# Reordering of the expert phase's row gathers and scatters on the Pool queue, the first block's hi/lo split on VectorE, and the last index chunk and second softmax of the routing phase

A Trainium2 kernel in raw Bass, reviewed for correctness before it was run.

## The reference

~~~python
import numpy as np
import jax
import jax.numpy as jnp
def _softmax(x, axis=-1):
    return jax.nn.softmax(x, axis=axis)
def _gelu(x):
    return jax.nn.gelu(x, approximate=True)
def _silu(x):
    return jax.nn.silu(x)
def _sigmoid(x):
    return jax.nn.sigmoid(x)
def _layernorm(x, axis=-1, eps=1e-05):
    m = jnp.mean(x, axis=axis, keepdims=True)
    v = jnp.var(x, axis=axis, keepdims=True)
    return (x - m) / jnp.sqrt(v + eps)
def _scatter_add(tgt, idx, src, axis=0):
    return tgt.at[idx].add(src)
def _segment_sum(src, seg, n):
    return jax.ops.segment_sum(src, seg, n)
kernel_name = 'mk_adaln_d1_jaxref_r4_f38356'
def setup_inputs(seed: int=0):
    np.random.seed(seed)
    _w = jnp.asarray
    def _L0_attn_setup():
        import jax, jax.numpy as jnp
        import numpy as np
        HEADS = 16
        DIM_HEAD = 64
        SCALE = DIM_HEAD ** (-0.5)
        key = jax.random.key(seed)
        k1, k2, k3 = jax.random.split(key, 3)
        B, N, D = (4, 1024, 256)
        inner = HEADS * DIM_HEAD
        x = jax.random.normal(k1, (B, N, D), dtype=jnp.float32)
        w_qkv = jax.random.normal(k2, (D, 3 * inner), dtype=jnp.float32) * D ** (-0.5)
        w_out = jax.random.normal(k3, (inner, D), dtype=jnp.float32) * inner ** (-0.5)
        b_out = jnp.zeros((D,), dtype=jnp.float32)
        return {'x': x, 'w_qkv': w_qkv, 'w_out': w_out, 'b_out': b_out}
    _L0_attn_in = _L0_attn_setup()
    def _L0_ffn_setup():
        import jax, jax.numpy as jnp
        import numpy as np
        B, S, F, E, K = (4, 256, 256, 8, 2)
        H = 4 * F
        key = jax.random.key(seed)
        ks = jax.random.split(key, 7)
        def xavier(k, shape):
            fan_in, fan_out = (shape[-2], shape[-1])
            scale = jnp.sqrt(6.0 / (fan_in + fan_out))
            return jax.random.uniform(k, shape, jnp.float32, -scale, scale)
        return {'x': jax.random.normal(ks[0], (B, S, F), jnp.float32), 'Wg': xavier(ks[1], (F, E)), 'bg': jnp.zeros((E,), jnp.float32), 'W1': xavier(ks[2], (E, F, H)), 'b1': jnp.zeros((E, H), jnp.float32), 'W2': xavier(ks[3], (E, H, F)), 'b2': jnp.zeros((E, F), jnp.float32)}
    _L0_ffn_in = _L0_ffn_setup()
    _L0_c = _w((lambda *s: np.random.randn(*s).astype(np.float32) * 0.05)(1, 256))
    _L0_wmod = _w((lambda *s: np.random.randn(*s).astype(np.float32) * 0.05)(256, 6 * 256) * 256 ** (-0.5))
    _d = {'L0_attn_x': _L0_attn_in['x'], 'L0_attn_w_qkv': _L0_attn_in['w_qkv'], 'L0_attn_w_out': _L0_attn_in['w_out'], 'L0_attn_b_out': _L0_attn_in['b_out'], 'L0_ffn_Wg': _L0_ffn_in['Wg'], 'L0_ffn_bg': _L0_ffn_in['bg'], 'L0_ffn_W1': _L0_ffn_in['W1'], 'L0_ffn_b1': _L0_ffn_in['b1'], 'L0_ffn_W2': _L0_ffn_in['W2'], 'L0_ffn_b2': _L0_ffn_in['b2'], 'L0_c': _L0_c, 'L0_wmod': _L0_wmod}
    _x0 = _d['L0_attn_x']
    _d['L0_attn_x'] = jax.random.normal(jax.random.fold_in(jax.random.key(seed), 1), (1, 4096, 256), dtype=_x0.dtype)
    del _x0
    return _d
def reference(L0_attn_x, L0_attn_w_qkv, L0_attn_w_out, L0_attn_b_out, L0_ffn_Wg, L0_ffn_bg, L0_ffn_W1, L0_ffn_b1, L0_ffn_W2, L0_ffn_b2, L0_c, L0_wmod):
    def _L0_attn_ref(x, w_qkv, w_out, b_out):
        import jax, jax.numpy as jnp
        import numpy as np
        HEADS = 16
        DIM_HEAD = 64
        SCALE = DIM_HEAD ** (-0.5)
        B, N, D = x.shape
        inner = HEADS * DIM_HEAD
        qkv = x @ w_qkv
        q, k, v = jnp.split(qkv, 3, axis=-1)
        def to_heads(t):
            return t.reshape(B, N, HEADS, DIM_HEAD).transpose(0, 2, 1, 3)
        q, k, v = (to_heads(q), to_heads(k), to_heads(v))
        q = jax.nn.softmax(q * SCALE, axis=-1)
        k = jax.nn.softmax(k, axis=-2)
        context = jnp.einsum('bhnd,bhne->bhde', q, k)
        out = jnp.einsum('bhde,bhnd->bhne', context, v)
        out = out.transpose(0, 2, 1, 3).reshape(B, N, inner)
        return out @ w_out + b_out
    def _L0_ffn_ref(x, Wg, bg, W1, b1, W2, b2):
        import jax, jax.numpy as jnp
        import numpy as np
        B, S, F, E, K = (4, 256, 256, 8, 2)
        H = 4 * F
        gate_probs = jax.nn.softmax(x @ Wg + bg, axis=-1)
        k = K
        _, top_idx = jax.lax.top_k(gate_probs, k)
        expert_mask = jax.nn.one_hot(top_idx, gate_probs.shape[-1], dtype=gate_probs.dtype).sum(-2)
        selected = gate_probs * expert_mask
        selected = selected / (selected.sum(-1, keepdims=True) + 1e-08)
        h = jax.nn.gelu(jnp.einsum('bsf,efh->bseh', x, W1) + b1)
        expert_out = jnp.einsum('bseh,ehf->bsef', h, W2) + b2[None, None]
        return jnp.einsum('bsef,bse->bsf', expert_out, selected)
    x = L0_attn_x
    mod = (_silu(L0_c) @ L0_wmod).reshape(L0_c.shape[0], 6, 1, -1)
    sa, ca, ga, sb, cb, gb = (mod[:, 0], mod[:, 1], mod[:, 2], mod[:, 3], mod[:, 4], mod[:, 5])
    ga = (2 * (ga >= 0) - 1) * jnp.maximum(jnp.abs(ga), 0.25)
    gb = (2 * (gb >= 0) - 1) * jnp.maximum(jnp.abs(gb), 0.25)
    h = _layernorm(x, axis=-1) * (1 + ca) + sa
    x = x + ga * _L0_attn_ref(h, L0_attn_w_qkv, L0_attn_w_out, L0_attn_b_out)
    h = _layernorm(x, axis=-1) * (1 + cb) + sb
    x = x + gb * _L0_ffn_ref(h, L0_ffn_Wg, L0_ffn_bg, L0_ffn_W1, L0_ffn_b1, L0_ffn_W2, L0_ffn_b2)
    return x
_drawn_inputs = setup_inputs
def setup_inputs(seed=0):
    import zlib
    import numpy as np
    out = dict(_drawn_inputs(seed))
    spreads = {'L0_attn_b_out': (0.0, 0.32),
     'L0_ffn_bg': (0.0, 0.504),
     'L0_ffn_b1': (0.0, 0.512),
     'L0_ffn_b2': (0.0, 0.417)}
    factors = {}
    for name, (base, spread) in spreads.items():
        noise = np.random.default_rng([zlib.crc32(name.encode()), seed]).standard_normal(out[name].shape)
        drawn = base * np.exp(spread * noise) if base else spread * noise
        out[name] = jnp.asarray(drawn.astype(out[name].dtype))
    for name, factor in factors.items():
        out[name] = (out[name] * factor).astype(out[name].dtype)
    return out
~~~

## The kernel before

This version passed the check below.

Parts that the change does not touch are left out, as marked.

~~~python
from contextlib import ExitStack
import concourse.bass as bass
from concourse import mybir
F32 = mybir.dt.float32
F32R = mybir.dt.float32r
BF16 = mybir.dt.bfloat16
F16 = mybir.dt.float16
I32 = mybir.dt.int32
ALU = mybir.AluOpType
ACT = mybir.ActivationFunctionType
AX = mybir.AxisListType.X
P = 128
N = 4096
D = 256
C = D // P
HD = 1024
J = HD // P
DH = 64
TILES = N // P
HALF = N // 2
WHOLE = 12582912.0
ST = 4
SBN = TILES // ST
STOK = ST * P
E = 8
FH = 1024
M = FH // P
GT = 16
GROUPS = TILES // GT
PAIRS = TILES // 2
CH = 4
CHUNKS = TILES // CH
GCH = GT // CH
HB = 3
KR = 4
BT = 384
BI = BT // P
COLS = N // P
META = E + 2
ROW = D + META
MAXB = 128
UNITS = 5
EPS = 1e-5
SCALE = DH ** -0.5
BIG = 3.0e38
# ... lines 46 to 67 left out
def adaln_block(nc, x, w_qkv, w_out, b_out, Wg, bg, W1, b1, W2, b2, cvec, wmod, out):
    ctx = ExitStack()
    with ctx:
        def sb(name, shape, dt, stack=ctx, side=None):
            return stack.enter_context(nc.sbuf_tensor(name, shape, dt, side=side))
        def sem(name):
            return ctx.enter_context(nc.semaphore(name))
        ps = ctx.enter_context(nc.psum_tensor("ps", [P, 8, 512], F32))
# ... lines 76 to 203 left out
        xrows = nc.dram_tensor("xrows", [N + BT, ROW], F32).ap()
# ... lines 205 to 310 left out
        FOUR = 4
        ONE = 1
        THREE = 3
        DMA3 = 48
        CONSTS = 8
        IOTAS = 5
        KT, TR, CX = 4, 6, 7
        LN_OF = (0, 1, 1, 2, 2, 3, 3, 3)
        KN = SBN * J
        LAST = KN - J
        AT, IX, RT, LG = 0, 3, 4, 6
        AHEAD = 3
        RK0 = GT * E
        MA, MB, MG, MW = 4, 5, 4, 6
# ... lines 325 to 353 left out
        def block_counter(eng, name):
            reg = eng.alloc_register(name)
            eng.reg_mov(reg, 0)
            return reg
        def now(eng, reg):
            return eng.snap(reg, min_val=0, max_val=MAXB)
        block = ctx.enter_context(nc.Block())
        @block.sync
        def _(sp):
# ... lines 363 to 371 left out
            for i in range(2):
                col = slice(i * 512, (i + 1) * 512)
                sp.dma_start(wqk_raw[:, :, col], wqk_t[:, :, col]).then_inc(s_wq[i], 16)
            for s in (1, 2):
                sp.dma_start(x_all[:, s * ST:(s + 1) * ST, :], x_t[:, s * ST:(s + 1) * ST, :]).then_inc(s_x[s], 16)
# ... lines 377 to 393 left out
            def store_x1(c):
                sp.wait_ge(s_x1, (c + 1) * CH)
                sp.dma_start(out_t[:, c * CH:(c + 1) * CH, :], x_all[:, c * CH:(c + 1) * CH, :]).then_inc(s_xo[c], 16)
            xrows_t = xrows[0:N, :].rearrange("(t p) d -> p t d", p=P)
            def store_rows(c):
                sp.wait_ge(s_x1, (c + 1) * CH)
                sp.dma_start(xrows_t[:, c * CH:(c + 1) * CH, 0:D], x_all[:, c * CH:(c + 1) * CH, :]).then_inc(s_xr, 16)
            def store_weights(g):
                sp.wait_ge(s_wts, g + 1)
# ... lines 403 to 425 left out
        def _(pool):
# ... lines 427 to 442 left out
            def w_low_k(c):
                pool.wait_ge(s_whqk, 2 * C + c + 1)
                pool.tensor_tensor(wqk_lo[:, c, HD:2 * HD], wqk_raw[:, c, HD:2 * HD], wqk_hi[:, c, HD:2 * HD].bitcast(F32), ALU.subtract).then_inc(s_wlk, 1)
            for c in range(C):
                w_low_k(c)
            def h_lo(s, c):
                pool.wait_ge(s_hhi, s * C + (c + 1))
                pool.tensor_tensor(h_q[:, s % HB, 1, c, :], h_all[:, c, s * STOK:(s + 1) * STOK], h_q[:, s % HB, 0, c, :].bitcast(F32), ALU.subtract).then_inc(s_hlo, 1)
            def q_norm(s, i):
                pool.wait_ge(s_qr, s * ST + (i + 1))
# ... lines 453 to 469 left out
            pool.iota(iota_lo[:, :], pattern=[[1, P]], base=0, channel_multiplier=0,
                      allow_small_or_imprecise_dtypes=True).then_inc(s_iota, 1)
            pool.iota(iota_hi[:, :], pattern=[[1, E * COLS]], base=0, channel_multiplier=0,
                      allow_small_or_imprecise_dtypes=True).then_inc(s_iota, 1)
            pool.iota(place_of[:, :, :], pattern=[[0, E], [P, COLS]], base=0, channel_multiplier=1,
                      allow_small_or_imprecise_dtypes=True).then_inc(s_iota, 1)
            pool.iota(pad_row[:, :].rearrange("p (a b) -> p a b", b=BI), pattern=[[0, E * COLS // BI + 1], [P, BI]], base=HALF,
                      channel_multiplier=1, allow_small_or_imprecise_dtypes=True).then_inc(s_iota, 1)
            pool.wait_ge(s_whi, 2)
            pool.tensor_tensor(w1_lo[0][:, :, :], w1_raw[:, :, :], w1_hi[0][:, :, :].bitcast(F32), ALU.subtract)
            pool.wait_ge(s_whi, 4)
            pool.tensor_tensor(w2_lo[0][:, :, :], w2_raw[:, :, :], w2_hi[0][:, :, :].bitcast(F32), ALU.subtract).then_inc(s_wlo, 1)
            pool.wait_ge(s_pad, 1)
            for i in range(BI):
                pool.dma_start(out[N + i * P:N + (i + 1) * P, :], pad[:, i, 0:D]).then_inc(s_added, 16)
            for c in range(CHUNKS):
                pool.wait_ge(s_xo[c], 16)
            pool.wait_ge(s_xr, 16 * (BI + CHUNKS + GROUPS))
            pool.wait_ge(s_idxr, 1)
            for i in range(BI):
                pool.indirect_dma_start(listed[:, i, :], None, xrows[:, :],
                                        bass.IndirectOffsetOnAxis(ap=ids[:, i:i + 1], axis=0)).then_inc(s_row0[i], 16)
            pool.wait_ge(s_counts, 1)
            numbers = block_numbers(pool, "pool")
            pool.wait_ge(s_meta, 1 + ONE)
            pool.wait_ge(s_bt, BI)
            for i in range(BI):
                pool.indirect_dma_start(listed[:, i, :], None, xrows[:, :],
                                        bass.IndirectOffsetOnAxis(ap=ids[:, BI + i:BI + i + 1], axis=0)).then_inc(s_rows if i < 2 else s_third, 16)
            pool.wait_ge(s_idxr, 2)
            g = block_counter(pool, "g_pool")
            def take_ids(ahead_col, n, col, size):
                pool.wait_ge(s_added, now(pool, u) * 16 + DMA3)
                pool.sem_inc(s_turn_pool, 1)
                pool.tensor_copy(y_id[:, 0:size], ids[:, bass.ds(col, size)]).then_inc(s_yid, 1)
                pool.wait_ge(s_meta, n + ONE)
                pool.sem_inc(s_turn_pool, 1)
                pool.tensor_copy(gid[:, :], ids[:, bass.ds(ahead_col, BI)]).then_inc(s_gid, 1)
            def gather(n, rows):
                pool.wait_ge(s_gid, n - 1)
                pool.wait_ge(s_bt, n + BI - 1)
                pool.sem_inc(s_turn_pool, 1)
                for i in range(rows):
                    pool.indirect_dma_start(listed[:, i, :], None, xrows[:, :],
                                            bass.IndirectOffsetOnAxis(ap=gid[:, i:i + 1], axis=0)).then_inc(s_rows if i < 2 else s_third, 16)
            def scatter(gv, size):
                pool.wait_ge(s_yid, gv + 1)
                for i in range(size):
                    pool.wait_ge(s_y, gv * 3 + (i + 1 + THREE))
                    pool.sem_inc(s_turn_pool, 1)
                    pool.indirect_dma_start(out[:, :], bass.IndirectOffsetOnAxis(ap=y_id[:, i:i + 1], axis=0),
                                            y[:, i if size == 3 else BI + i, :], None, compute_op=ALU.add).then_inc(s_added, 16)
                pool.reg_add(u, u, size)
            at = pool.alloc_register("at_pool")
            u = block_counter(pool, "u_pool")
            v = block_counter(pool, "v_pool")
            to = pool.alloc_register("to_pool")
            def expert(e, par, three, two, last):
                nb = three + two
                pool.reg_mov(to, e * COLS)
                def ahead(j):
                    over = j // nb
                    col = e * COLS + 2 * j + three
                    if last:
                        pool.reg_mov(at, col * (1 - over))
                    else:
                        pool.reg_mov(at, col + over * (COLS - 2 * nb - three) + j // (nb + 1))
                    return pool.snap(at, min_val=0, max_val=E * COLS - 1)
                with pool.Fori(0, three) as b:
                    gv = now(pool, g)
                    take_ids(ahead(b + 2), gv + 2, pool.snap(to, min_val=0, max_val=E * COLS - 3), 3)
                    gather(gv + 2, BI)
                    scatter(gv, 3)
                    pool.reg_add(v, v, 1)
                    pool.reg_add(to, to, 3)
                    pool.reg_add(g, g, 1)
                with pool.Fori(0, two) as b:
                    gv = now(pool, g)
                    take_ids(ahead(three + b + 2), gv + 2, pool.snap(to, min_val=0, max_val=E * COLS - 2), 2)
                    gather(gv + 2, 2 if last else BI)
                    scatter(gv, 2)
                    if not last:
                        pool.reg_add(v, v, 1)
                    pool.reg_add(to, to, 2)
                    pool.reg_add(g, g, 1)
            experts(pool, numbers, expert)
            pool.wait_ge(s_added, now(pool, u) * 16 + DMA3)
            pool.wait_ge(s_rows, now(pool, g) * 32 + 32)
            pool.wait_ge(s_third, now(pool, v) * 16 + 16)
            pool.sem_inc(s_done, 1)
        @block.scalar
        def _(act):
            act.sem_inc(s_gelu, FOUR)
            def h_hi(s, c):
                act.wait_ge(s_xt, s * C + (c + 1))
                if c == 0 and s >= HB:
                    act.wait_ge(s_kt, (s - HB + 1) * J)
                    after(act, s_hlo, (s - HB) * C)
                bank = xt_bank(s, c)
                hi = act.activation(h_q[:, s % HB, 0, c, :], ps[:, bank, :], ACT.Identity, bias=modc[:, 0, c:c + 1],
                                    scale=modc[:, 1, c:c + 1])
                if s == 0:
                    hi.then_inc(s_hhi, 1)
                    return
                act.activation(h_all[:, c, s * STOK:(s + 1) * STOK], ps[:, bank, :], ACT.Identity, bias=modc[:, 0, c:c + 1],
                               scale=modc[:, 1, c:c + 1]).then_inc(s_hhi, 1)
# ... lines 576 to 601 left out
            def w_high(half, c):
                col = slice(half * 512, (half + 1) * 512)
                act.activation(wqk_hi[:, c, col], wqk_raw[:, c, col], ACT.Copy).then_inc(s_whqk, 1)
            act.wait_ge(s_wq[0], 16)
            w_high(0, 0)
# ... lines 607 to 625 left out
            for n in range(KN):
# ... lines 627 to 636 left out
                if j % 2 == 0:
                    if j and s + 1 < SBN:
                        q_e(s + 1, j // 2 - 1)
                    elif not j:
                        q_e(s, ST - 1)
                if s == SBN - 1 and j in (6, 7):
                    half = j - 6
                    act.wait_ge(s_wvT, half + 1)
# ... lines 645 to 650 left out
            def w_part(par, n):
                if n < 2:
                    act.activation(w1_hi[par][:, n, :], w1_raw[:, n, :], ACT.Copy).then_inc(s_whi, 1)
                else:
                    m = slice((n - 2) * 4, (n - 2) * 4 + 4)
                    act.activation(w2_hi[par][:, m, :], w2_raw[:, m, :], ACT.Copy).then_inc(s_whi, 1)
            def copy_T(q):
                act.wait_ge(s_rT, q + 1)
                after(act, s_lg, q - 1)
                act.activation(x1T[:, q % 2, :], ps[:, RT + q % 2, :], ACT.Copy).then_inc(s_rTc, 1)
            def soft(g):
                act.wait_ge(s_lgs, g + 1)
                act.activation(probs[:, :, :], logit[:, :, :], ACT.Exp).then_inc(s_pe, 1)
            def lo_hot(c, ks=range(2)):
# ... lines 665 to 667 left out
                for k in ks:
                    for i in range(CH):
                        act.activation(at_lo[:, cc, k, i, :], iota_lo[:, :], ACT.Abs, scale=-1.0, bias=spot_lo[:, g, k, cc * CH + i:cc * CH + i + 1]).then_inc(s_abs, 1)
                act.wait_ge(s_abs, (c * 2 + len(ks)) * CH)
                one = at_lo[:, cc, 0:len(ks), :, :].rearrange("p k i c -> p (k i c)")
                act.activation(one, one, ACT.Relu, scale=-1.0, bias=1.0).then_inc(s_loA, 1)
            act.wait_ge(s_const, CONSTS)
            act.wait_ge(s_iota, IOTAS)
            for q in range(PAIRS):
                copy_T(q)
                if 2 <= q < 6:
                    if q == 2:
                        act.wait_ge(s_w1raw, 16)
                    if q == 4:
                        act.wait_ge(s_w2raw, 16)
                    w_part(0, q - 2)
                if q == 9:
                    soft(0)
                if q == 14:
                    lo_hot(0)
            lo_hot(1)
            lo_hot(2)
            soft(1)
            lo_hot(3)
            for c in range(GCH, CHUNKS - 1):
                lo_hot(c)
            lo_hot(CHUNKS - 1, range(1))
            act.wait_ge(s_const, CONSTS)
            act.activation(silu_t[:, 0:1], mean_w[:, 0:1], ACT.Gelu_apprx_tanh)
            act.wait_ge(s_counts, 1)
            numbers = block_numbers(act, "act")
            g = block_counter(act, "g_act")
            def block_full(n, cols):
                act.wait_ge(s_bt, n + BI)
                for c in range(C):
                    act.activation(xT_full[:, c, 0:cols], ps[:, XTB + c, 0:cols], ACT.Identity,
                                   bias=modc[:, 2, c:c + 1], scale=modc[:, 3, c:c + 1]).then_inc(s_bfull, 1)
            for i in range(BI):
                act.wait_ge(s_bt, i + 1)
                for c in range(C):
                    act.activation(xT_full[:, c, i * P:(i + 1) * P], ps[:, XT0[i] + c, 0:P], ACT.Identity,
                                   bias=modc[:, 2, c:c + 1], scale=modc[:, 3, c:c + 1]).then_inc(s_bfull, 1)
            w = block_counter(act, "w_act")
            def expert(e, par, three, two, last):
                def rows_block(size, parts):
                    T = size * P
                    gv = now(act, g)
                    if parts:
                        act.wait_ge(s_wlo, now(act, w) + ONE)
                        act.sem_inc(s_turn_act, 1)
                        act.wait_ge(s_w1raw, (e + 2) * 16)
                        w_part(1 - par, 0)
                        w_part(1 - par, 1)
                    for k in range(M // 2):
                        act.wait_ge(s_f1, gv * 4 + (k + 1))
                        for m in (2 * k, 2 * k + 1):
                            src = ps[:, k, (m % 2) * T:(m % 2 + 1) * T] if size == 2 else ps[:, m % 4, 0:T]
                            ins = act.activation(hid[:, m, 0:T], src, ACT.Gelu_apprx_tanh, bias=b1_col[:, e, m:m + 1])
                        ins.then_inc(s_gelu, 1)
                        act.wait_ge(s_gelu, gv * 4 + (k + 1 + FOUR))
                        m = slice(2 * k, 2 * k + 2)
                        act.activation(hid_hi[:, m, 0:T], hid[:, m, 0:T], ACT.Copy).then_inc(s_hidhi, 1)
                    if parts:
                        act.wait_ge(s_w2raw, (e + 2) * 16)
                        w_part(1 - par, 2)
                        w_part(1 - par, 3)
                        act.reg_add(w, w, 1)
                    block_full(gv + 1, 2 * P if last and size == 2 else BT)
                    act.reg_add(g, g, 1)
                with act.Fori(0, three) as b:
                    rows_block(3, not last)
                with act.Fori(0, two) as b:
# ... lines 740 to 742 left out
        def _(dve):
            chain = Link(dve, s_dve)
            link = chain.link
            dve.sem_inc(s_y, THREE)
            dve.sem_inc(s_hid, FOUR)
            dve.sem_inc(s_meta, ONE)
            def first_root(r, v, i):
                link(dve.tensor_scalar(i, v.bitcast(I32), 1, None, ALU.logical_shift_right))
# ... lines 751 to 783 left out
            def q_a(s, i):
# ... lines 785 to 790 left out
                dve.tensor_tensor(q_exp[:, i % 2, :].rearrange("p (h d) -> p h d", d=DH), q,
                                  bc(q_max[:, i % 2, :], 2, [P, 2 * J, DH]), ALU.subtract).then_inc(s_qs, 1)
            def q_b(s, i):
                dve.wait_ge(s_qe, s * ST + (i + 1))
                link(dve.tensor_reduce(q_sum[:, i % 2, :], q_exp[:, i % 2, :].rearrange("p (h d) -> p h d", d=DH), AX, ALU.add))
                dve.reciprocal(q_rec[:, i % 2, :], q_sum[:, i % 2, :]).then_inc(s_qr, 1)
            def w_low(n):
                dve.wait_ge(s_whqk, n + 1)
                col = slice((n // C) * 512, (n // C + 1) * 512)
                dve.tensor_tensor(wqk_lo[:, n % C, col], wqk_raw[:, n % C, col], wqk_hi[:, n % C, col].bitcast(F32), ALU.subtract).then_inc(s_wlqk, 1)
            def h_0(c):
                dve.wait_ge(s_hhi, c + 1)
                link(dve.tensor_scalar(h_all[:, c, 0:STOK], ps[:, xt_bank(0, c), :], modc[:, 1, c:c + 1], modc[:, 0, c:c + 1], ALU.mult, ALU.add))
                dve.tensor_tensor(h_q[:, 0, 1, c, :], h_all[:, c, 0:STOK], h_q[:, 0, 0, c, :].bitcast(F32), ALU.subtract).then_inc(s_hlo0, 1)
            dve.wait_ge(s_cT, 1)
            dve.tensor_copy(b1_col[:, :, :].rearrange("p e m -> p (e m)"), ps[:, 0, 64:128])
# ... lines 807 to 885 left out
            def acc(n):
                s, j = divmod(n, J)
                dve.wait_ge(s_ctx, n - n % 2 + 2 if paired(n) else n + 1)
                dve.wait_ge(s_al, n + 1)
                after(dve, s_acc, n - J + 1)
# ... lines 891 to 930 left out
            dve.wait_ge(s_wgm, 1)
            dve.tensor_tensor(wg_mod[:, :, :], wg_mod[:, :, :], bc(ps[:, MW, E:2 * E], 1, [P, C, E]), ALU.subtract).then_inc(s_bgr, 1)
            dve.wait_ge(s_bgr, 1)
            dve.wait_ge(s_fold, 1)
# ... lines 935 to 967 left out
            def scale(g):
# ... lines 969 to 973 left out
                link(dve.tensor_reduce(red[:, :], logit[:, :, :], AX, ALU.max))
                dve.tensor_tensor(logit[:, :, :], logit[:, :, :], bc(red[:, :], 2, shape), ALU.subtract).then_inc(s_lgs, 1)
                dve.wait_ge(s_lgs, g + 1)
            def first(g):
# ... lines 978 to 998 left out
            def place(g):
# ... lines 1000 to 1005 left out
                link(dve.tensor_scalar(spot_t[:, :, :], spot_k[:, :, :], 1.0 / P, -0.5 * (P - 1) / P, ALU.mult, ALU.add))
                link(dve.tensor_scalar(spot_hi[:, g, :, :], spot_t[:, :, :], WHOLE, WHOLE, ALU.add, ALU.subtract))
                dve.scalar_tensor_tensor(spot_lo[:, g, :, :], spot_hi[:, g, :, :], -float(P), spot_k[:, :, :], ALU.mult, ALU.add).then_inc(s_lohi, 1)
                dve.wait_ge(s_lohi, g + 1)
            def count_blocks():
# ... lines 1011 to 1019 left out
                dve.tensor_scalar(narrow[:, :], units[:, :], 1, None, ALU.arith_shift_right).then_inc(s_counts, 1)
            def hi_hot(c, ks=range(2)):
                g, cc = divmod(c, GCH)
                after(dve, s_idx, c - GCH + 1)
                for k in ks:
                    for i in range(CH):
                        last = dve.tensor_scalar(at_hi[:, cc, k, i, :], iota_hi[:, :], spot_hi[:, g, k, cc * CH + i:cc * CH + i + 1],
                                                 token_of[:, c * CH + i:c * CH + i + 1], ALU.is_equal, ALU.mult)
                    last.then_inc(s_hiD, 1)
            def lo_hot(c, k):
                g, cc = divmod(c, GCH)
                after(dve, s_idx, c - GCH + 1)
                for i in range(CH):
                    last = dve.tensor_scalar(at_lo[:, cc, k, i, :], iota_lo[:, :], spot_lo[:, g, k, cc * CH + i:cc * CH + i + 1], None, ALU.is_equal)
                last.then_inc(s_loD, 1)
            dve.wait_ge(s_bo, TILES)
            dve.wait_ge(s_const, CONSTS)
            dve.wait_ge(s_iota, IOTAS)
            for q in range(PAIRS):
# ... lines 1039 to 1047 left out
                    second(0)
                if q == 12:
                    weigh(0)
                if q == 13:
                    place(0)
                if q == 14:
                    hi_hot(0)
                if q == 15:
                    hi_hot(1)
            spread(1)
            root(1)
            scale(1)
            first(1)
            second(1)
            weigh(1)
            hi_hot(2, (0,))
            place(1)
            hi_hot(2, (1,))
            for c in range(GCH - 1, CHUNKS - 1):
                hi_hot(c)
            lo_hot(CHUNKS - 1, 1)
            hi_hot(CHUNKS - 1)
            link(dve.tensor_tensor(counts_f[:, :], list_next[:, :], list_start[:, :], ALU.subtract))
            link(dve.tensor_tensor(place_of[:, :, :], place_of[:, :, :], bc(counts_f[:, :], 2, [P, E, COLS]), ALU.is_ge))
            link(dve.tensor_tensor(pad_t[:, :], place_of[:, :, :].rearrange("p e c -> p (e c)"), pad_row[:, 0:E * COLS], ALU.mult))
            dve.tensor_scalar(ids[:, E * COLS:E * COLS + BI - 1], pad_row[:, E * COLS:E * COLS + BI - 1], float(HALF), None, ALU.add)
            dve.wait_ge(s_idx, CHUNKS)
            for cols in (slice(0, 2 * BI), slice(2 * BI, E * COLS)):
                dve.scalar_tensor_tensor(ids[:, cols], ps[:, IX, cols], float(HALF), pad_t[:, cols], ALU.add, ALU.add).then_inc(s_idxr, 1)
            count_blocks()
            dve.wait_ge(s_counts, 1)
            numbers = block_numbers(dve, "dve")
            g = block_counter(dve, "g_dve")
            chain.enter(dve.alloc_register("dve_chain"))
            def block_parts(n, cols):
                for c in range(C):
                    dve.wait_ge(s_bfull, n * C + ((BI - 1) * C + c + 1))
                    link(dve.tensor_copy(xT_hi[:, c, 0:cols], xT_full[:, c, 0:cols]))
                    last = dve.tensor_tensor(xT_lo[:, c, 0:cols], xT_full[:, c, 0:cols], xT_hi[:, c, 0:cols].bitcast(F32), ALU.subtract)
                last.then_inc(s_blo, 1)
            def normalize(i):
                return dve.tensor_scalar(listed[:, i, 0:D], listed[:, i, 0:D], listed[:, i, D + E:D + E + 1],
                                         listed[:, i, D + E + 1:D + E + 2], ALU.mult, ALU.add)
            def take(n, units_):
                dve.wait_ge(s_rows, n * 32)
                if units_ == BI:
                    dve.wait_ge(s_third, n * 16)
                dve.tensor_copy(y_next[:, 0:units_, :], listed[:, 0:units_, D:D + E]).then_inc(s_meta, 1)
                normalize(0)
                normalize(1).then_inc(s_norm, 1 if units_ == BI else 2)
            def take_third():
                normalize(2).then_inc(s_norm, 1)
            for i in range(BI):
                dve.wait_ge(s_row0[i], 16)
                normalize(i).then_inc(s_norm, 1)
            dve.tensor_copy(y_next[:, :, :], listed[:, :, D:D + E]).then_inc(s_meta, 1)
            for i in range(BI):
                r = slice(i * P, (i + 1) * P)
                for c in range(C):
                    dve.wait_ge(s_bfull, i * C + (c + 1))
                    link(dve.tensor_copy(xT_hi[:, c, r], xT_full[:, c, r]))
                    last = dve.tensor_tensor(xT_lo[:, c, r], xT_full[:, c, r], xT_hi[:, c, r].bitcast(F32), ALU.subtract)
            last.then_inc(s_blo, 1)
            chain.end()
            dve.wait_ge(s_b2, 16)
            w = block_counter(dve, "w_dve")
            u = block_counter(dve, "u_dve")
            wide_u = block_counter(dve, "wide_u_dve")
            narrow_u = block_counter(dve, "narrow_u_dve")
            def expert(e, par, three, two, last_expert):
                def w_low_part(n):
                    dve.wait_ge(s_whi, now(dve, w) * 4 + (n + 1 + FOUR))
                    if n < 2:
                        return dve.tensor_tensor(w1_lo[1 - par][:, n, :], w1_raw[:, n, :], w1_hi[1 - par][:, n, :].bitcast(F32), ALU.subtract)
                    m = slice((n - 2) * 4, (n - 2) * 4 + 4)
                    return dve.tensor_tensor(w2_lo[1 - par][:, m, :], w2_raw[:, m, :], w2_hi[1 - par][:, m, :].bitcast(F32), ALU.subtract)
                def rows_block(size, parts):
                    T = size * P
                    ahead = 2 if last_expert and size == 2 else BI
                    chain.begin()
                    gv = now(dve, g)
                    dve.wait_ge(s_meta, gv + (1 + ONE))
                    dve.wait_ge(s_y, gv * 3 + THREE)
                    link(dve.tensor_copy(y_w[:, :, :], y_next[:, :, :]))
# ... lines 1132 to 1134 left out
                    for k in range(M // 2):
                        if k == 2:
                            take(gv + 1, ahead)
                        if k == 3 and ahead == BI:
                            take_third()
                        dve.wait_ge(s_hidhi, gv * 4 + (k + 1))
                        m = slice(2 * k, 2 * k + 2)
                        dve.tensor_tensor(hid_lo[:, m, 0:T], hid[:, m, 0:T], hid_hi[:, m, 0:T].bitcast(F32), ALU.subtract).then_inc(s_hid, 1)
                    if parts:
                        w_low_part(2)
                    block_parts(gv + 1, ahead * P)
                    dve.wait_ge(s_added, now(dve, wide_u if size == 3 else narrow_u) * 16 + DMA3)
                    def rows_out(i):
                        dve.wait_ge(s_f2, gv * 3 + (i + 1 + THREE))
                        bank = Y2 if i == 2 else Y0 + i
                        slot = i if size == 3 else BI + i
                        link(dve.tensor_tensor(y[:, slot, :], ps[:, bank, 0:D], b2_bc[:, e, :], ALU.add))
                        dve.scalar_tensor_tensor(y[:, slot, :], y[:, slot, :], y_w[:, i, e:e + 1], gates[:, 1, :], ALU.mult, ALU.mult).then_inc(s_y, 1 if i < size - 1 else BI - i)
                    rows_out(0)
                    if parts:
                        w_low_part(3).then_inc(s_wlo, 1)
                        dve.reg_add(w, w, 1)
                    for i in range(1, size):
                        rows_out(i)
                    chain.end()
                    dve.reg_add(g, g, 1)
                    dve.reg_add(u, u, size)
                    dve.reg_mov(wide_u if size == 3 else narrow_u, u)
                with dve.Fori(0, three) as b:
                    rows_block(3, not last_expert)
                if not last_expert:
# ... lines 1166 to 1170 left out
        def _(pe):
            pe.sem_inc(s_f2, THREE)
            pe.wait_ge(s_const, 1)
            pe.wait_ge(s_c, 32)
            pe.transpose(ps[:, 0, 0:C], c_rows[:, :], ident[0:C, 0:C])
            pe.transpose(ps[:, 0, 64:64 + E * M], b1_rows[:, :], ident[0:E * M, 0:E * M]).then_inc(s_cT, 1)
            def modulation(bank, ks):
                for n, k in enumerate(ks):
                    for c2 in range(C):
                        for c in range(C):
# ... lines 1181 to 1328 left out
                        last = pe.transpose(ps[:, RT + q % 2, i * D + c * P:i * D + (c + 1) * P],
                                            x_all[:, 2 * q + i, c * P:(c + 1) * P], ident[:, :])
                last.then_inc(s_rT, 1)
            def logits(q):
                g, n = divmod(q, GT // 2)
                pe.wait_ge(s_rTc, q + 1)
                for i in range(2):
                    for c in range(C):
                        last = pe.matmul(ps[:, LG + g, (2 * n + i) * E:(2 * n + i + 1) * E],
                                         x1T[:, q % 2, i * D + c * P:i * D + (c + 1) * P], wg_mod[:, c, :],
                                         start=c == 0, stop=c == C - 1)
                last.then_inc(s_lg, 1)
            def ranks(g):
                pe.wait_ge(s_ch, g + 1)
                pe.matmul(ps[:, LG + g, RK0:RK0 + (GT + 1) * E], before_bf[:, :], chosen_bf[:, g, :, :], start=True, stop=False)
                for i in range(GT):
                    last = pe.matmul(ps[:, LG + g, RK0 + (i + 1) * E:RK0 + (GT + 1) * E], ones_bf[:, :],
                                     bc(chosen_bf[:, g, i, :], 1, [P, GT - i, E]), start=False, stop=i == GT - 1)
                last.then_inc(s_rk, 1)
            def index(c):
                cc = c % GCH
                pe.wait_ge(s_loA, c + 1)
                for k in range(2):
                    pe.wait_ge(s_hiD, c * 2 + k + 1)
                    if c == CHUNKS - 1 and k == 1:
                        pe.wait_ge(s_loD, 1)
                    for i in range(CH):
                        last = pe.matmul(ps[:, IX, 0:E * COLS], at_lo[:, cc, k, i, :], at_hi[:, cc, k, i, :],
                                         start=c == 0 and k == 0 and i == 0, stop=c == CHUNKS - 1 and k == 1 and i == CH - 1)
                last.then_inc(s_idx, 1)
            for q in range(AHEAD):
                attend(q)
            pe.wait_ge(s_bgr, 1)
            for q in range(PAIRS):
                rows_T(q)
                if q + AHEAD < PAIRS:
                    attend(q + AHEAD)
                logits(q)
                if q == 10:
                    ranks(0)
            index(0)
            index(1)
            ranks(1)
            for c in range(2, CHUNKS):
                index(c)
            pe.wait_ge(s_counts, 1)
            numbers = block_numbers(pe, "pe")
            g = block_counter(pe, "g_pe")
            def block_T(n, units_):
                pe.wait_ge(s_norm, n * 2 + (BI - 1))
# ... lines 1379 to 1390 left out
            def expert(e, par, three, two, last_expert):
                def first(gv, size):
                    T = size * P
                    pe.wait_ge(s_blo, gv + 1)
                    for m in range(M):
                        k = m // 2
                        if size == 3 and m in (4, 6):
                            pe.wait_ge(s_gelu, gv * 4 + (k - 1 + FOUR))
                        if m == (3 if size == 3 else 6):
                            pe.wait_ge(s_y, gv * 3 + THREE)
                        to = ps[:, k, (m % 2) * T:(m % 2 + 1) * T] if size == 2 else ps[:, m % 4, 0:T]
                        col = slice(m * P, (m + 1) * P)
                        for w_, a, st, sp_ in three_terms([((w1_hi[par][:, c, col], w1_lo[par][:, c, col]), (xT_hi[:, c, 0:T], xT_lo[:, c, 0:T])) for c in range(C)]):
                            last = pe.matmul(to, w_, a, start=st, stop=sp_)
                        if m % 2:
                            last.then_inc(s_f1, 1)
                def second(gv, size, i, chunks):
                    bank = Y2 if i == 2 else Y0 + i
                    if 0 in chunks and i == 2:
                        pe.wait_ge(s_gelu, gv * 4 + (M // 2 + FOUR))
                    r = slice(i * P, (i + 1) * P)
                    for m in chunks:
                        if i == 0 and m % 2 == 0:
                            pe.wait_ge(s_hid, gv * 4 + (m // 2 + 1 + FOUR))
                        for a, w_, st, sp_ in three_terms([((hid_hi[:, m, r], hid_lo[:, m, r]), (w2_hi[par][:, m, :], w2_lo[par][:, m, :]))]):
                            last = pe.matmul(ps[:, bank, 0:D], a, w_, start=m == 0 and st, stop=m == M - 1 and sp_)
                    if M - 1 in chunks:
                        last.then_inc(s_f2, 1 if i < size - 1 else BI - i)
                pe.wait_ge(s_wlo, now(pe, w) + 1)
                pe.sem_inc(s_turn_pe, 1)
                most, end = range(0, M - 2), range(M - 2, M)
                with pe.Fori(0, three) as b:
                    gv = now(pe, g)
                    first(gv, 3)
                    second(gv, 3, 0, most)
# ... lines 1426 to 1443 left out
_INS = ['L0_attn_x', 'L0_attn_w_qkv', 'L0_attn_w_out', 'L0_attn_b_out', 'L0_ffn_Wg', 'L0_ffn_bg', 'L0_ffn_W1',
        'L0_ffn_b1', 'L0_ffn_W2', 'L0_ffn_b2', 'L0_c', 'L0_wmod']
def kernel(**inputs):
# ... lines 1447 to 1452 left out
    for name in _INS:
        a = _np.ascontiguousarray(inputs[name])
        arrays[f"in_{name}"] = a
        args.append(nc.dram_tensor(f"in_{name}", a.shape, _mybir.dt.from_np(a.dtype), kind="ExternalInput").ap())
    args.append(nc.dram_tensor("out", (N + BT, D), _mybir.dt.float32, kind="ExternalOutput").ap())
# ... lines 1458 to 1461 left out
~~~

## The change

The change shortens waits around the mixture-of-experts phase without altering the arithmetic. On the Pool queue the gather for block n+2 is issued before the wait on the previous block's scatter-adds, with each index copy moved next to the DMA that uses it. VectorE starts splitting the first block's transposed rows as soon as the first unit is ready, and copies the routing metadata afterwards. The second softmax runs earlier on ScalarE, and the last index chunk takes choice 1 first, because VectorE builds its one-hot while ScalarE is still building choice 0.

~~~diff
--- before.py
+++ after.py
@@ -497,23 +497,22 @@
                 pool.indirect_dma_start(listed[:, i, :], None, xrows[:, :],
                                         bass.IndirectOffsetOnAxis(ap=ids[:, BI + i:BI + i + 1], axis=0)).then_inc(s_rows if i < 2 else s_third, 16)
             pool.wait_ge(s_idxr, 2)
             g = block_counter(pool, "g_pool")
-            def take_ids(ahead_col, n, col, size):
-                pool.wait_ge(s_added, now(pool, u) * 16 + DMA3)
-                pool.sem_inc(s_turn_pool, 1)
-                pool.tensor_copy(y_id[:, 0:size], ids[:, bass.ds(col, size)]).then_inc(s_yid, 1)
+            def gather(col, n, rows):
                 pool.wait_ge(s_meta, n + ONE)
                 pool.sem_inc(s_turn_pool, 1)
-                pool.tensor_copy(gid[:, :], ids[:, bass.ds(ahead_col, BI)]).then_inc(s_gid, 1)
-            def gather(n, rows):
+                pool.tensor_copy(gid[:, :], ids[:, bass.ds(col, BI)]).then_inc(s_gid, 1)
                 pool.wait_ge(s_gid, n - 1)
                 pool.wait_ge(s_bt, n + BI - 1)
                 pool.sem_inc(s_turn_pool, 1)
                 for i in range(rows):
                     pool.indirect_dma_start(listed[:, i, :], None, xrows[:, :],
                                             bass.IndirectOffsetOnAxis(ap=gid[:, i:i + 1], axis=0)).then_inc(s_rows if i < 2 else s_third, 16)
-            def scatter(gv, size):
+            def scatter(col, gv, size):
+                pool.wait_ge(s_added, now(pool, u) * 16 + DMA3)
+                pool.sem_inc(s_turn_pool, 1)
+                pool.tensor_copy(y_id[:, 0:size], ids[:, bass.ds(col, size)]).then_inc(s_yid, 1)
                 pool.wait_ge(s_yid, gv + 1)
                 for i in range(size):
                     pool.wait_ge(s_y, gv * 3 + (i + 1 + THREE))
                     pool.sem_inc(s_turn_pool, 1)
@@ -536,22 +535,20 @@
                         pool.reg_mov(at, col + over * (COLS - 2 * nb - three) + j // (nb + 1))
                     return pool.snap(at, min_val=0, max_val=E * COLS - 1)
                 with pool.Fori(0, three) as b:
                     gv = now(pool, g)
-                    take_ids(ahead(b + 2), gv + 2, pool.snap(to, min_val=0, max_val=E * COLS - 3), 3)
-                    gather(gv + 2, BI)
-                    scatter(gv, 3)
+                    gather(ahead(b + 2), gv + 2, BI)
+                    scatter(pool.snap(to, min_val=0, max_val=E * COLS - 3), gv, 3)
+                    pool.reg_add(to, to, 3)
                     pool.reg_add(v, v, 1)
-                    pool.reg_add(to, to, 3)
                     pool.reg_add(g, g, 1)
                 with pool.Fori(0, two) as b:
                     gv = now(pool, g)
-                    take_ids(ahead(three + b + 2), gv + 2, pool.snap(to, min_val=0, max_val=E * COLS - 2), 2)
-                    gather(gv + 2, 2 if last else BI)
-                    scatter(gv, 2)
+                    gather(ahead(three + b + 2), gv + 2, 2 if last else BI)
+                    scatter(pool.snap(to, min_val=0, max_val=E * COLS - 2), gv, 2)
+                    pool.reg_add(to, to, 2)
                     if not last:
                         pool.reg_add(v, v, 1)
-                    pool.reg_add(to, to, 2)
                     pool.reg_add(g, g, 1)
             experts(pool, numbers, expert)
             pool.wait_ge(s_added, now(pool, u) * 16 + DMA3)
             pool.wait_ge(s_rows, now(pool, g) * 32 + 32)
@@ -685,10 +682,10 @@
                     soft(0)
                 if q == 14:
                     lo_hot(0)
             lo_hot(1)
+            soft(1)
             lo_hot(2)
-            soft(1)
             lo_hot(3)
             for c in range(GCH, CHUNKS - 1):
                 lo_hot(c)
             lo_hot(CHUNKS - 1, range(1))
@@ -1065,9 +1062,9 @@
             hi_hot(2, (1,))
             for c in range(GCH - 1, CHUNKS - 1):
                 hi_hot(c)
             lo_hot(CHUNKS - 1, 1)
-            hi_hot(CHUNKS - 1)
+            hi_hot(CHUNKS - 1, (1, 0))
             link(dve.tensor_tensor(counts_f[:, :], list_next[:, :], list_start[:, :], ALU.subtract))
             link(dve.tensor_tensor(place_of[:, :, :], place_of[:, :, :], bc(counts_f[:, :], 2, [P, E, COLS]), ALU.is_ge))
             link(dve.tensor_tensor(pad_t[:, :], place_of[:, :, :].rearrange("p e c -> p (e c)"), pad_row[:, 0:E * COLS], ALU.mult))
             dve.tensor_scalar(ids[:, E * COLS:E * COLS + BI - 1], pad_row[:, E * COLS:E * COLS + BI - 1], float(HALF), None, ALU.add)
@@ -1096,19 +1093,22 @@
                 normalize(0)
                 normalize(1).then_inc(s_norm, 1 if units_ == BI else 2)
             def take_third():
                 normalize(2).then_inc(s_norm, 1)
+            def unit_parts(i, c):
+                r = slice(i * P, (i + 1) * P)
+                dve.wait_ge(s_bfull, i * C + (c + 1))
+                link(dve.tensor_copy(xT_hi[:, c, r], xT_full[:, c, r]))
+                return dve.tensor_tensor(xT_lo[:, c, r], xT_full[:, c, r], xT_hi[:, c, r].bitcast(F32), ALU.subtract)
             for i in range(BI):
                 dve.wait_ge(s_row0[i], 16)
                 normalize(i).then_inc(s_norm, 1)
+                if i == 1:
+                    unit_parts(0, 0)
+            for i, c in [(i, c) for i in range(BI) for c in range(C)][1:]:
+                last = unit_parts(i, c)
+            last.then_inc(s_blo, 1)
             dve.tensor_copy(y_next[:, :, :], listed[:, :, D:D + E]).then_inc(s_meta, 1)
-            for i in range(BI):
-                r = slice(i * P, (i + 1) * P)
-                for c in range(C):
-                    dve.wait_ge(s_bfull, i * C + (c + 1))
-                    link(dve.tensor_copy(xT_hi[:, c, r], xT_full[:, c, r]))
-                    last = dve.tensor_tensor(xT_lo[:, c, r], xT_full[:, c, r], xT_hi[:, c, r].bitcast(F32), ALU.subtract)
-            last.then_inc(s_blo, 1)
             chain.end()
             dve.wait_ge(s_b2, 16)
             w = block_counter(dve, "w_dve")
             u = block_counter(dve, "u_dve")
@@ -1346,16 +1346,18 @@
                                      bc(chosen_bf[:, g, i, :], 1, [P, GT - i, E]), start=False, stop=i == GT - 1)
                 last.then_inc(s_rk, 1)
             def index(c):
                 cc = c % GCH
-                pe.wait_ge(s_loA, c + 1)
-                for k in range(2):
-                    pe.wait_ge(s_hiD, c * 2 + k + 1)
-                    if c == CHUNKS - 1 and k == 1:
+                final = c == CHUNKS - 1
+                for n, k in enumerate((1, 0) if final else (0, 1)):
+                    if final and k == 1:
                         pe.wait_ge(s_loD, 1)
+                    else:
+                        pe.wait_ge(s_loA, c + 1)
+                    pe.wait_ge(s_hiD, c * 2 + n + 1)
                     for i in range(CH):
                         last = pe.matmul(ps[:, IX, 0:E * COLS], at_lo[:, cc, k, i, :], at_hi[:, cc, k, i, :],
-                                         start=c == 0 and k == 0 and i == 0, stop=c == CHUNKS - 1 and k == 1 and i == CH - 1)
+                                         start=c == 0 and n == 0 and i == 0, stop=final and n == 1 and i == CH - 1)
                 last.then_inc(s_idx, 1)
             for q in range(AHEAD):
                 attend(q)
             pe.wait_ge(s_bgr, 1)
~~~

## The check

The check is the build for the chip, then a run in the instruction-level simulator with its race detector on. The run must end, and the outputs must be finite and agree with the reference within bounds. The ways it can end:

A. it passes
B. a data race: two accesses to the same memory (SBUF, PSUM or DRAM) that nothing orders, a PSUM bank conflict among them
C. a semaphore race: a wait that different increments can meet, or an increment or clear that is not ordered with a wait and can change what the wait sees
D. deadlock or hang: instructions wait on each other for ever, whether the build finds the cycle, the simulator stops, or the run times out
E. NaN or inf turns up in an output or on the way
F. wrong values: finite, but they differ from the reference by more than the check allows
G. a read of memory that was never written or still holds another tile's data, or an access out of bounds
H. the build refuses the kernel: no space, an operand or instruction that the hardware rules do not allow, or a check of the builder such as low-precision accumulation
I. the chip stops the program with an error

## The review, before the run

**Pool index copies and DMAs.** `y_id` is rewritten only after `pool.wait_ge(s_added, now(pool, u) * 16 + DMA3)`. `u` counts all earlier scatters and `DMA3` the three pad writes. That wait still precedes every scatter of the block, so accumulating DMAs on `out` from different blocks stay serialised. The gather now runs ahead of it, but it reads `xrows` and writes `listed`, which no scatter touches.

**`listed` reuse.** `gather(…, gv + 2, …)` waits `s_meta >= gv + 3`. The count is ONE, plus the initial copy, plus `take(1)` to `take(gv+1)`, which is exactly gv + 3. It also waits `s_bt >= gv + 4`: three initial units plus blocks 1 to gv+1. Both waits remain in front of the DMAs.

**`gid` reuse.** The copy at trip gv overwrites offsets read by the gather for block gv+1. `take(gv+1)` waited `s_rows >= (gv+1)*32`, and also `s_third` when it takes three units.

The gap is the last expert's first two-unit block. `ahead` is 2 there, yet the previous trip gathered `BI` rows, so nothing waits for the third gather before all of `gid` is rewritten. The old order also waited for the later-issued scatters first, but no semaphore tied those to that gather. If the old code was accepted because offsets are read at issue, the new code is equal. If it was accepted through queue order, the new code loses that edge. In time, the overwrite comes nearly a block after the gather is issued. This place deserves the least trust.

**Pool progress.** Gather gv+2 needs `take(gv+1)` and the transposes of block gv+1, both done in trip gv of VectorE and TensorE. Neither depends on scatter gv. VectorE's own `s_added` wait in block gv concerns earlier blocks, whose scatters Pool issued in earlier trips. No cycle results.

**Pool registers.** `to`, `g` and `u` are bumped only after their last use in the trip. Swapping the `to` and `v` additions changes nothing.

**First block on VectorE.** `unit_parts(0, 0)` sits after `normalize(1)` and before `s_row0[2]`. It waits `s_bfull >= 1`, which ScalarE raises after `s_bt >= 1`. That needs TensorE to transpose unit 0 with at most two `s_norm` increments. The TensorE lines are not shown. The separate `s_row0[i]`, `s_norm`, `s_bt` and `XT0[i]` point to per-unit waits, and `block_T`'s pattern `n * 2 + (BI - 1)` is 2 for n = 0. Only a wait for three would hang.

The six (i, c) pairs are each handled once: one early, five through `[1:]`. `s_blo` still follows the last pair, and the link count is unchanged.

**`y_next`.** The copy is later, but it reads columns D to D+E, which `normalize` does not write. Pool's `s_meta >= 2` holds off the overwriting gather. `rows_block` waits `s_meta >= gv + 2` before reading `y_next`.

**Last index chunk.** Fourteen `s_hiD` increments precede chunk 7. `hi_hot(CHUNKS - 1, (1, 0))` gives 15 for choice 1 and 16 for choice 0. TensorE takes k=1 with n=0 (wait 15 and `s_loD`), then k=0 with n=1 (wait 16 and `s_loA >= 8`). ScalarE's `lo_hot(CHUNKS - 1, range(1))` writes only the k=0 slot. `start` fires once at chunk 0 and `stop` once at the end. The sums are integers plus zeros, so order is harmless.

**Earlier `soft(1)`.** It needs `s_lgs >= 2` from `scale(1)`. VectorE reaches that after `hi_hot(0)` and `hi_hot(1)`, which use free slots. TensorE has done every `logits` before `index(0)`, and from ScalarE `index(0)` and `index(1)` need only `lo_hot(0)` and `lo_hot(1)`, still ahead there. `probs` keeps its old guard, because `lo_hot(2)` gave no needed ordering.

**Shapes and space.** No allocation, dtype or slice bound changes. `ids[:, bass.ds(col, BI)]` keeps its limits.

Chances: A 80%, B 8%, C 2%, D 5%, E 0.5%, F 2%, G 1%, H 1%, I 0.5%.

Forecast: A

## The result

The version failed with a data race.

~~~text
RaceCondition: Single-core race (core 0)
WRITE(gid) without proper synchronization with prior op READ(gid) that updates s_third to 464, but this WRITE only waited on s_third >= 448.
Prior Instruction I-1927 :  PL DMACopy out=[dt.float32@listed_set+532:[[798, 128], [1, 266]]] in=[dt.float32@xrows_set:[[266, 4480], [1, 266]], dt.int32@gid_set+2:[[3, 128], [1, 1]], R[Pool_last_index_1925]] queue=qPoolDynamic mode=Copy oob_is_err=True cce_op=AluOpType.bypass single_packet=False ant_dge_precooked=False  update:S[s_third]+=16
Current Instruction I-2007 :  PL TensorCopy out=[dt.int32@gid_set:[[3, 128], [1, 3]]] in=[dt.int32@ids_set:R[Pool_tmp_2010][[258, 128], [1, 3]]]  update:S[s_gid]++1
~~~

## The repair

A later version passed the same check. Against the failing version:

~~~diff
--- before.py
+++ after.py
@@ -495,19 +495,19 @@
             pool.wait_ge(s_bt, BI)
             for i in range(BI):
                 pool.indirect_dma_start(listed[:, i, :], None, xrows[:, :],
                                         bass.IndirectOffsetOnAxis(ap=ids[:, BI + i:BI + i + 1], axis=0)).then_inc(s_rows if i < 2 else s_third, 16)
             pool.wait_ge(s_idxr, 2)
             g = block_counter(pool, "g_pool")
             def gather(col, n, rows):
                 pool.wait_ge(s_meta, n + ONE)
                 pool.sem_inc(s_turn_pool, 1)
-                pool.tensor_copy(gid[:, :], ids[:, bass.ds(col, BI)]).then_inc(s_gid, 1)
+                pool.tensor_copy(gid[:, 0:rows], ids[:, bass.ds(col, rows)]).then_inc(s_gid, 1)
                 pool.wait_ge(s_gid, n - 1)
                 pool.wait_ge(s_bt, n + BI - 1)
                 pool.sem_inc(s_turn_pool, 1)
                 for i in range(rows):
                     pool.indirect_dma_start(listed[:, i, :], None, xrows[:, :],
                                             bass.IndirectOffsetOnAxis(ap=gid[:, i:i + 1], axis=0)).then_inc(s_rows if i < 2 else s_third, 16)
             def scatter(col, gv, size):
                 pool.wait_ge(s_added, now(pool, u) * 16 + DMA3)
                 pool.sem_inc(s_turn_pool, 1)
~~~

## Why

**The pending read.** The tool names a gather that reads `gid_set+2`, writes `listed_set+532` (2 × 266, slot 2) and brings `s_third` to 464. This is the `i == 2` DMA of a three-row gather.

464 / 16 = 29. The first `s_third` increment comes from the gather for block 1 before the loops, so this is the 28th loop gather. Only the last expert's two-unit loop gathers fewer than three rows, and nothing raises `s_third` after it begins. The read therefore belongs to trip gv = 27 and fetches block 29.

**The write.** The flagged TensorCopy writes three columns of `gid`: `pool.tensor_copy(gid[:, :], ids[:, bass.ds(col, BI)])`. In trip gv = 28 it first waits `s_meta >= gv + 3 = 31`. That count is ONE, the initial copy and `take(1)` to `take(29)`.

`take(n, units_)` waits `s_rows >= n * 32`, but waits `s_third >= n * 16` only `if units_ == BI`. In trip 27 `take(28, 3)` waited 28 × 16 = 448, which is the value in the message. Had trip 28 taken three units, `take(29)` would have waited 464. So trip 28 is the first trip of the last expert's two-unit loop, where `ahead` is 2. Columns 0 and 1 are covered by `s_rows >= 928`; column 2 is covered by nothing.

**Why the earlier version passed.** There, `take_ids` began with `pool.wait_ge(s_added, now(pool, u) * 16 + DMA3)`, ahead of the `gid` copy. Within a trip the gather was issued before the scatter on the same Pool queue. In trip 28 that wait therefore covered scatters of trip 27, issued after the 464 gather.

The change moved the wait into `scatter`, below the `gid` copy. The last `s_added` wait before the write is now trip 27's, which covers scatters only up to trip 26. All of those precede the pending gather. VectorE's own `s_added` waits reached by then also concern earlier blocks, so they supply no substitute.

It is an inference that the detector accepted this edge through queue order. The diff and the two outcomes fit it, and the tool does not state it. The DMA page gives a physical basis: a completion increment lands only after earlier writes of the same SDMA engine, and a Pool DMA posts one from all 16 engines.

**The repair.** The line is now `pool.tensor_copy(gid[:, 0:rows], ids[:, bass.ds(col, rows)])`. When `rows` is 2, the copy no longer touches column 2, so the two accesses no longer overlap.

Pool uses `2 if last else BI` in the two-unit loop, and VectorE uses `ahead = 2 if last_expert and size == 2 else BI`. The two conditions match trip by trip. Whenever the copy still writes column 2, `take` has waited for every earlier `s_third` increment. This removes the hazard itself, and the earlier gather keeps its early issue. Columns 0 and 1 remain guarded by `s_rows`.

**What has nothing to do with it.** The last index chunk's order, the earlier `soft(1)`, `unit_parts`, the later `y_next` copy and the reordered `reg_add` lines stand unchanged in the version that passed.

**Not settled.** The evidence does not show how many trips the last expert's three-unit loop, in which trip 27 lay, took.

## On a chip

Wrong output on a chip looks unlikely: in the lines shown, slot 2 of block 29 is not consumed, because `take(29)` uses two units and later gathers fill only slots 0 and 1, and either index comes from `ids`. Whether the late read can happen at all is not settled: the GPSIMD page says consecutive Pool instructions do not order the Q7 cores, but the wait on `s_yid` after trip 27's `y_id` copy comes between the gather and the rewrite, and no page shown says when an indirect DMA's offsets are read. No chip run is shown, and the lines of `block_T` after its first wait are left out. This rests on the code and that page.

## The review in hindsight

The review found the exact place: the last expert's first two-unit trip, where `ahead` is 2 and "nothing waits for the third gather before all of `gid` is rewritten". It called it the place deserving least trust, yet forecast A and gave B 8%.

The step that went wrong is the weighing of two alternatives. The review wrote "If the old code was accepted because offsets are read at issue, the new code is equal." It also said, rightly, that under queue order the new code loses the edge, and then favoured the first alternative without evidence for it. The closing remark that the overwrite comes "nearly a block after" offered elapsed time in place of an order.

Two things in the code pointed to B. The review itself accepted that `y_id`, also an index tile, is rewritten only after the scatters' completion count on `s_added`; the same rule for column 2 of `gid` asks for a completion wait that covers the third gather. The diff also moves the `s_added` wait from above the `gid` copy to below it. The DMA page's rule on strongly ordered increments shows that the old wait on a later Pool DMA did say something about the earlier gather. Once that wait moved, no completion edge remained for column 2.

The review's arithmetic on `s_meta`, the `s_hiD` counts and the reordered index chunk was sound.

## What to carry to other kernels

When a wait is moved past an instruction, list every buffer it may have ordered, including reads by DMAs issued earlier on the same queue than the one whose semaphore it names. Treat the index tile of an indirect DMA as being read until that DMA completes. Look hard at the tail trips where a conditional wait such as `if units_ == BI` is skipped while the write still covers the full width; here, narrowing the write to the columns whose earlier reads had been waited for removed the overlap.
